# A change to a kernel

A Trainium2 kernel in Tile for eight cores. Each change is traced through the code before it is run; then its result is given, and at the end why.

## The inputs

From the reference program:

~~~python
kernel_name = 'mk_conv_seq_d1_conv_nchw256_6c61c6'
~~~

The reference program's inputs, by name, type and shape, before any split over the cores:

~~~text
x: bfloat16 [8, 256, 96, 96]
L0_conv_qkv_w: bfloat16 [768, 256]
L0_conv_qkv_b: bfloat16 [768]
L0_conv_proj_w: bfloat16 [256, 256]
L0_conv_proj_b: bfloat16 [256]
L0_conv_lpe_w: bfloat16 [256, 1, 3, 3]
L0_conv_lpe_b: bfloat16 [256]
L0_conv_lpe_scale: bfloat16 [1]
L0_conv_rpb_table: bfloat16 [529, 8]
L0_conv_ec_w: bfloat16 [1, 1, 3, 3]
L0_conv_bn1_g: bfloat16 [1]
L0_conv_bn1_b: bfloat16 [1]
L0_conv_nl_w: bfloat16 [1, 1]
L0_conv_nl_b: bfloat16 [1]
L0_conv_fr_w: bfloat16 [256, 256, 1, 1]
L0_conv_bn2_g: bfloat16 [256]
L0_conv_bn2_b: bfloat16 [256]
~~~

## The kernel

This version passes the check below. Parts that the changes do not touch are left out, as marked.

~~~python
import contextlib
import math
import numpy as np
import ml_dtypes
import concourse.bass as bass
from concourse import mybir
from concourse.libnrt import get_dma_mask_from_physical
F32 = mybir.dt.float32
BF = mybir.dt.bfloat16
ACT = mybir.ActivationFunctionType
OP = mybir.AluOpType
AX = mybir.AxisListType
GROUPS = [list(range(8))]
HW = 9216
NSAFE = 136
I32 = mybir.dt.int32
I16 = mybir.dt.int16
EPS = 1e-5
def input_shard_spec():
    return {"x": (("core_a", "core_b", "hbm"), None, None, None)}
def _consts():
    n = np.arange(96)
# ... lines 23 to 65 left out
def kernel(tc, ins, outs):
# ... lines 67 to 70 left out
    C = _consts()
    pid = nc.partition_id()
    es = contextlib.ExitStack()
    with es:
        pool = lambda name, bufs=1: es.enter_context(tc.tile_pool(name=name, bufs=bufs))
# ... lines 76 to 79 left out
        def psum_layout(**kw):
            with contextlib.ExitStack() as e3:
                pools.clear()
                for n, (banks, bufs) in kw.items():
                    pools[n] = (e3.enter_context(tc.psum_pool(name="ps_" + n, bufs=bufs)), banks)
                yield
        def PS(n="S"):
            p, banks = pools[n]
            return p.tile([128, 2, 512], F32, name="t_" + n)
        def PD(dt=F32):
            return pools["F"][0].tile([128, 512 if dt == F32 else 1024], dt, name="t_F")
        def evac(o, i):
            nc.any.tensor_copy(o, i)
        def inl(name):
            return nc.inline_tensor(C[name], name="k_" + name)[:]
        big = pool("big")
        BIG = big.tile([128, 24608], BF, name="BIG")
        x3 = x[0].rearrange("(t p) h w -> p t (h w)", p=128)
        CA = cst.tile([128, 225], BF, name="CA")
        nc.sync.dma_start(out=CA[:], in_=inl("ca"))
        IDN = CA[:, 0:128]
        DT = CA[0:96, 128:225]
        CB = cst.tile([128, 256 + 1024 + 768 + 128 + 96], BF, name="CB")
        SELM = CB[:, 0:256].rearrange("p (v c) -> p v c", v=8)
        SELR = CB[:, 256:1280].rearrange("p (v c) -> p v c", v=8)
        SELB = CB[:, 1280:2048].rearrange("p (v c) -> p v c", v=6)
        JM = CB[:, 2048:2176]
        IT = CB[0:96, 2176:2272]
        ONEF = cst.tile([128, 128], F32, name="onef")
        nc.vector.memset(ONEF[:], 1.0)
        XH = BIG[0:96, 0:12320]
        A1 = BIG[0:96, 12320:24608].rearrange("p (k c) -> p k c", c=128)
        def load_xh(t):
            for i in range(4):
                nc.sync.dma_start(
                    out=XH[:, i * 3072 : (i + 1) * 3072].rearrange("h (c w) -> h c w", w=96),
                    in_=x[0, t * 128 + i * 32 : t * 128 + (i + 1) * 32].rearrange("c h w -> h c w"))
            nc.gpsimd.memset(XH[:, 12288:12320], 0.0)
        def wload(eng, ap, n_out):
            nat = scratch(128, n_out // 128, 256)
            eng.dma_start(out=nat, in_=ap.rearrange("(n p) c -> p n c", p=128))
            return nat
        def wT(nat, n_out, name):
            nt = n_out // 128
            res = cst.tile([128, 2, n_out], BF, name=name)
            for n in range(nt):
                ps = PD(BF)
                for t in range(2):
                    nc.tensor.transpose(ps[:, t * 128 : t * 128 + 128], nat[:, n, t * 128 : (t + 1) * 128], IDN)
                nc.vector.tensor_copy(res[:, :, n * 128 : (n + 1) * 128], ps[:, 0:256].rearrange("p (t f) -> p t f", t=2))
            return res
        def vec(ap, nt, name, eng=nc.gpsimd):
            raw = cst.tile([128, nt], BF, name=name + "r")
            eng.dma_start(out=raw[:], in_=ap.rearrange("(n p) -> p n", p=128), allow_slow_non_contiguous=True)
            r = cst.tile([128, nt], F32, name=name)
            nc.vector.tensor_copy(r[:], raw[:])
            return r
        def scal(ap, n, name):
            raw = cst.tile([128, n], BF, name=name + "r")
            nc.gpsimd.dma_start(out=raw[:], in_=ap.partition_broadcast(128))
            r = cst.tile([128, n], F32, name=name)
            nc.vector.tensor_copy(r[:], raw[:])
            return r
        lay = contextlib.ExitStack()
        lay.enter_context(psum_layout(S=(2, 2), F=(1, 4)))
        t2 = nc.dram_tensor("scr_t2", [8, 529], BF)
        flag8 = small.tile([8, 1], F32, name="flag8")
        EB = cst.tile([128, 10, 144], BF, name="EB")
        LB = cst.tile([128, 10, 144], BF, name="LB")
        W = {}
        def bias_load():
# ... lines 151 to 154 left out
            JR = scratch(16, 4, 128)
            PV = scratch(1, 128)
# ... lines 157 to 160 left out
            def hank(k, dst, mr, c_lo, n):
                (nc.gpsimd, nc.sync)[k % 2].dma_start(out=dst, in_=E2[c_lo : c_lo + n, :, mr * 12 : mr * 12 + 144])
# ... lines 163 to 184 left out
        def weights_late():
# ... lines 186 to 191 left out
            lbr = cst.tile([128, 4], BF, name="lbr")
            for j in range(2):
                nc.gpsimd.dma_start(out=lbr[64 * j : 64 * j + 64, :], in_=g("lpe_b").rearrange("(n p) -> p n", p=64), allow_slow_non_contiguous=True)
            W["lbx"] = cst.tile([128, 4], F32, name="lbx")
# ... lines 196 to 199 left out
            lwr = cst.tile([96, 24], BF, name="lwr")
# ... lines 201 to 203 left out
            vb16 = cst.tile([128, 2], BF, name="vb16")
# ... lines 205 to 208 left out
                    nc.tensor.matmul(ppb[:, t : t + 1], lhsT=W["P"][:, s, t * 128 : (t + 1) * 128], rhs=vb16[:, s : s + 1],
                                     start=(s == 0), stop=(s == 1))
            nc.vector.tensor_tensor(pb[:], pb[:], ppb[:, 0:2], OP.add)
            W["DG"] = cst.tile([96, 24, 32], BF, name="DG")
# ... lines 213 to 216 left out
        def bn_coef(mean, var, gam, bet, n, nm):
            sc = small.tile([128, n], F32, name=nm + "s")
            sh = small.tile([128, n], F32, name=nm + "t")
            nc.vector.tensor_scalar(sc[:], var, EPS, None, OP.add)
            nc.scalar.activation(sc[:], sc[:], ACT.Sqrt)
            nc.vector.reciprocal(sc[:], sc[:])
            nc.vector.tensor_tensor(sc[:], sc[:], gam, OP.mult)
            nc.vector.tensor_tensor(sh[:], mean, sc[:], OP.mult)
            nc.vector.tensor_tensor(sh[:], bet, sh[:], OP.subtract)
            return sc, sh
        def stage_a1(src, dst, clo, chi):
            for c0 in range(clo, chi, 4):
                ps = PD()
                for i in range(4):
                    nc.tensor.matmul(ps[:, i * 96 : (i + 1) * 96], lhsT=src[:, (c0 + i) * 96 : (c0 + i) * 96 + 128],
                                     rhs=DT[:, 0:96], start=True, stop=True)
                evac(dst[:, 0:96, c0 : c0 + 4].rearrange("p k i -> p i k"), ps[0:96, 0:384].rearrange("p (i k) -> p i k", i=4))
        class Row:
            pass
        scr_m = nc.dram_tensor("scr_m", [96, 96], BF)
        mp = small.tile([96, 98], F32, name="mp")
        cc0 = small.tile([128, 1], F32, name="cc0")
        nc.vector.memset(mp[:], 0.0)
        def spectrum(t, fqs, AF):
            mxr = [None, None]
            Q = Row()
            def part_a(c):
                stage_a1(XH, A1, c * 64, c * 64 + 64)
                if c == 1 and t == 0:
                    load_xh(1)
            def part_b(b):
                if b == 0:
                    nc.gpsimd.memset(AF[:, HW:], 0.0)
                    for o in range(2):
                        mxr[o] = fqs.tile([128, 768], BF, name=f"mxr{o}")
# ... lines 252 to 264 left out
            def part_c():
                mm = fqs.tile([128, 2], F32, name="mm")
                nc.vector.tensor_reduce(mm[:, 0:1], mxr[0][:], AX.X, OP.max)
                nc.vector.tensor_reduce(mm[:, 1:2], mxr[1][:], AX.X, OP.min)
                inv = fqs.tile([128, 1], F32, name="inv")
                inv_b = fqs.tile([128, 1], BF, name="inv_b")
                prod = fqs.tile([128, 1], F32, name="prod")
                nc.vector.tensor_scalar_add(inv[:], mm[:, 0:1], 1e-6)
                nc.vector.reciprocal(inv[:], inv[:])
                nc.vector.tensor_copy(inv_b[:], inv[:])
                nc.vector.tensor_tensor(prod[:], inv[:], mm[:, 1:2], OP.mult)
                Q.inv_b, Q.prod = inv_b, prod
            def part_d():
                inv_b, prod = Q.inv_b, Q.prod
                pm = PD()
                for k in range(96):
                    nc.tensor.matmul(pm[:, k : k + 1], lhsT=AF[:, k * 96 : k * 96 + 128], rhs=inv_b[:], start=True, stop=True)
                nc.tensor.matmul(pm[:, 128:129], lhsT=ONEF[:], rhs=prod[:], start=True, stop=True)
                if t == 0:
                    nc.vector.tensor_copy(cc0[:], pm[:, 128:129])
                    nc.vector.tensor_copy(mp[:, 1:97], pm[0:96, 0:96])
                else:
                    nc.vector.tensor_tensor(cc0[:], cc0[:], pm[:, 128:129], OP.add)
                    nc.vector.tensor_tensor(mp[:, 1:97], mp[:, 1:97], pm[0:96, 0:96], OP.add)
            return [lambda: part_a(0), lambda: part_a(1), lambda: part_b(0), lambda: part_b(1), part_c, part_d]
        NM = Row()
        def n_conv():
            nc.vector.tensor_scalar(mp[:, 1:97], mp[:, 1:97], cc0[0:96, :], 1.0 / 256, OP.subtract, OP.mult)
            SH = small.tile([96, 3, 96], F32, name="SH")
            nc.gpsimd.dma_start(out=SH[:], in_=inl("sh"))
            T3 = small.tile([96, 3, 96], F32, name="T3")
            for a in range(3):
                nc.vector.tensor_scalar(T3[:, a, :], SH[:, 0, :], W["ec"][0:96, 3 * a : 3 * a + 1], None, OP.mult)
                for b in (1, 2):
                    nc.vector.scalar_tensor_tensor(T3[:, a, :], SH[:, b, :], W["ec"][0:96, 3 * a + b : 3 * a + b + 1],
                                                   T3[:, a, :], OP.mult, OP.add)
            pc = PD()
            for a in range(3):
                nc.tensor.matmul(pc[0:96, 0:96], lhsT=T3[:, a, :], rhs=mp[:, a : a + 96], start=(a == 0), stop=(a == 2))
            NM.conv1 = small.tile([96, 96], F32, name="conv1")
            nc.vector.tensor_copy(NM.conv1[:], pc[0:96, 0:96])
            sq = small.tile([96, 96], F32, name="sq")
            NM.st = small.tile([96, 2], F32, name="st")
            nc.vector.tensor_reduce(NM.st[:, 0:1], NM.conv1[:], AX.X, OP.add)
            nc.vector.tensor_tensor(sq[:], NM.conv1[:], NM.conv1[:], OP.mult)
            nc.vector.tensor_reduce(NM.st[:, 1:2], sq[:], AX.X, OP.add)
        def n_stats():
            pst = PD()
            nc.tensor.matmul(pst[:, 0:2], lhsT=ONEF[0:96, :], rhs=NM.st[:], start=True, stop=True)
            s1 = small.tile([128, 2], F32, name="s1")
            nc.vector.tensor_copy(s1[:], pst[:, 0:2])
            NM.s1a = small.tile([128, 8, 2], F32, name="s1a")
            with tc.collective(replica_groups=GROUPS, shared_outs=[NM.s1a[:]], sems=1, alternate_barrier_sems=True) as cc:
                inc = cc.remote_dma_broadcast_einops(NM.s1a[:], s1[:], remote_sem=cc.sems[0], repeat="R p f -> S p R f")
                cc.wait_inc(cc.sems[0], inc, acquire=[NM.s1a[:]])
        def n_bn():
            tot = small.tile([128, 2], F32, name="tot")
            nc.vector.tensor_reduce(tot[:], NM.s1a[:].rearrange("p r f -> p f r"), AX.X, OP.add)
            nc.vector.tensor_scalar(tot[:], tot[:], 1.0 / (8 * HW), None, OP.mult)
            va = small.tile([128, 1], F32, name="va")
            nc.vector.tensor_tensor(va[:], tot[:, 0:1], tot[:, 0:1], OP.mult)
            nc.vector.tensor_tensor(va[:], tot[:, 1:2], va[:], OP.subtract)
            a1, d1 = bn_coef(tot[:, 0:1], va[:], W["b1g"][:], W["b1b"][:], 1, "bn1")
            NM.le = small.tile([96, 96], F32, name="le")
            nc.vector.tensor_scalar(NM.le[:], NM.conv1[:], a1[0:96, :], d1[0:96, :], OP.mult, OP.add)
            nc.vector.tensor_scalar_max(NM.le[:], NM.le[:], 0.0)
            NM.ls = small.tile([96, 1], F32, name="ls")
            nc.vector.tensor_reduce(NM.ls[:], NM.le[:], AX.X, OP.add)
        def n_gate():
            pl = PD()
            nc.tensor.matmul(pl[:, 0:1], lhsT=ONEF[0:96, :], rhs=NM.ls[:], start=True, stop=True)
            po = small.tile([128, 1], F32, name="po")
            nc.vector.tensor_scalar(po[:], pl[:, 0:1], 1.0 / HW, None, OP.mult)
            ng = small.tile([128, 1], F32, name="ng")
            nc.scalar.activation(ng[:], po[:], ACT.Sigmoid, bias=W["nlb"][:], scale=W["nlw"][:])
            nc.vector.tensor_tensor(ng[:], ng[:], W["lsc"][:], OP.mult)
            mk = small.tile([96, 96], F32, name="mk")
            nc.scalar.activation(mk[:], NM.le[:], ACT.Sigmoid, bias=1.0, scale=-1.0)
            NM.mkb = small.tile([96, 96], BF, name="mkb")
            nc.vector.tensor_scalar(NM.mkb[:], mk[:], ng[0:96, :], None, OP.mult)
        def n_store():
            pmk = PD(BF)
            nc.tensor.transpose(pmk[0:96, 0:96], NM.mkb[:], IDN[0:96, 0:96])
            mkT = small.tile([96, 96], BF, name="mkT")
            nc.vector.tensor_copy(mkT[:], pmk[0:96, 0:96])
            nc.sync.dma_start(out=scr_m[:], in_=mkT[:])
        noise = [n_conv, n_stats, n_bn, n_gate, n_store]
        SC = 32 ** -0.5
        GRP = ((0, 3), (3, 3), (6, 2))
        scr_v = [nc.dram_tensor(f"scr_v{r}", [128, 256], BF) for r in range(8)]
        XT = BIG[0:96, :]
        XTv = BIG[0:96, 0 : 256 * 96].rearrange("p (c h) -> p c h", h=96)
        accR = small.tile([128, 144], F32, name="accR")
        accI = small.tile([128, 144], F32, name="accI")
        def make_pools(es2, nb, sfx, nvz):
            P = Row()
            op = lambda n, b: es2.enter_context(tc.tile_pool(name=n + sfx, bufs=b))
            P.pa = op("pa", 1)
            P.pr = op("pr", nb)
            P.pp = op("pp", nb)
            P.po = op("po", 4 if nb > 1 else 1)
            P.pl = op("pl", 1)
            P.n = nvz
            P.XR = {}
            P.XRA = P.pl.tile([128, 9248], BF, name="XRA")
            P.VRZ = [P.pa.tile([128, 8, 256], BF, name=f"vrz{i}") for i in range(nvz)]
            P.KBL = [P.pa.tile([128, 2, 8, 128], BF, name=f"kbl{i}") for i in range(nvz)]
            for i in range(nvz):
                nc.gpsimd.memset(P.VRZ[i][:], 0.0)
                nc.gpsimd.memset(P.KBL[i][:], 0.0)
            return P
        def qkv(r, P):
            R = Row()
            pr = P.pr
            def load():
                xi = pr.tile([128, 2, 1152], BF, name="xi")
                nc.sync.dma_start(out=xi[:], in_=x3[:, :, r * 1152 : (r + 1) * 1152])
                R.xw = pr.tile([128, 2, 8, 144], BF, name="xw")
                for t in range(2):
                    nc.gpsimd.tensor_copy(
                        R.xw[:, t].rearrange("p w (a b) -> p w a b", b=12),
                        xi[:, t].rearrange("p (a w b) -> p w a b", a=12, w=8))
                R.xr = pr.tile([128, 2, 8, 16], BF, name="xr")
                nc.gpsimd.tensor_copy(R.xr[:], R.xw[:, :, :, 128:144])
                R.Q = pr.tile([128, 2, 8, 144], BF, name="Q")
                R.K = pr.tile([128, 2, 8, 144], BF, name="K")
                R.V = pr.tile([128, 8, 256], BF, name="V")
                R.kb = P.KBL[r % P.n]
                R.vz = P.VRZ[r % P.n]
            def proj_qk(ms):
                for m in ms:
                    for w0 in range(0, 8, 2):
                        ps = PD()
                        for t in range(2):
                            nc.tensor.matmul(ps[:, 0:288], lhsT=WQ[:, t, m * 128 : (m + 1) * 128],
                                             rhs=R.xw[:, t, w0 : w0 + 2, :], start=(t == 0), stop=(t == 1))
                        dst = (R.Q if m < 2 else R.K)[:, m % 2, w0 : w0 + 2, :].rearrange("p i f -> p (i f)")
                        if m < 2:
                            nc.vector.tensor_scalar(dst, ps[:, 0:288], qb[:, m : m + 1], None, OP.add)
                        else:
                            nc.scalar.activation(dst, ps[:, 0:288], ACT.Identity, bias=qb[:, m : m + 1])
                    if m >= 2:
                        for j in range(4):
                            nc.gpsimd.tensor_copy(R.kb[32 * j : 32 * j + 32, m - 2, :, 32 * j : 32 * j + 16],
                                                  R.K[32 * j : 32 * j + 32, m - 2, :, 128:144])
            def proj_v():
                ps = PD()
                for t in range(2):
                    nc.tensor.matmul(ps[:, 0:256], lhsT=R.xr[:, t, :, :].rearrange("p w k -> p (w k)"), rhs=WQ[:, t, 512:768],
                                     start=(t == 0), stop=(t == 1))
                vt = pr.tile([128, 256], BF, name="vt")
                evac(vt[:], ps[:, 0:256])
                nc.sync.dma_start(out=scr_v[r][:], in_=vt[:])
                for j in range(4):
                    for q in range(2):
                        nc.sync.dma_start(
                            out=R.vz[32 * j : 32 * j + 16, :, q * 128 + 32 * j : q * 128 + 32 * j + 32],
                            in_=scr_v[r][:, q * 128 + 32 * j : q * 128 + 32 * j + 32].rearrange("(w k) d -> k w d", k=16))
                for i0 in range(0, 8, 2):
                    ps = PD()
                    for i in range(2):
                        for t in range(2):
                            nc.tensor.matmul(ps[:, i * 256 : (i + 1) * 256], lhsT=R.xw[:, t, i0 + i, 0:128], rhs=WQ[:, t, 512:768],
                                             start=(t == 0), stop=(t == 1))
                    evac(R.V[:, i0 : i0 + 2, :].rearrange("p i f -> p (i f)"), ps[:])
            R.load = load
            R.pieces = [proj_v, lambda: proj_qk((2, 3)), lambda: proj_qk((0, 1))]
            return R
        def scores(R, ps, s, w0, nw):
            for b in range(2):
                for w in range(nw):
                    o = ps[:, b, w * 144 : (w + 1) * 144]
                    if s < 4:
                        h = 2 * s + b
                        q, j = h // 4, h % 4
                        nc.tensor.matmul(o, lhsT=R.K[32 * j : 32 * j + 32, q, w0 + w, 0:128],
                                         rhs=R.Q[32 * j : 32 * j + 32, q, w0 + w, :], start=True, stop=True)
                    else:
                        nc.tensor.matmul(o, lhsT=R.kb[:, b, w0 + w, :], rhs=R.Q[:, b, w0 + w, :], start=True, stop=True)
        def fast_probs(R, P, w0, nw):
            nn = nw * 144
            Pt = P.pp.tile([128, 10, 3, 144], BF, name="Pt")
            st_ = Row()
            st_.Pt = Pt
            def probs(s, ps):
                pt = Pt[:, 2 * s : 2 * s + 2, 0:nw, :]
                nc.scalar.activation(pt.rearrange("p b w f -> p b (w f)"), ps[:, :, 0:nn], ACT.Exp, scale=SC)
                nc.vector.tensor_tensor(pt, pt, EB[:, 2 * s : 2 * s + 2, :].unsqueeze(2).to_broadcast([128, 2, nw, 144]), OP.mult)
            def main(q):
                pss = [PS(), PS()]
                for w in range(nw):
                    for j in range(4):
                        nc.tensor.matmul(pss[j // 2][:, j % 2, w * 144 : (w + 1) * 144],
                                         lhsT=R.K[32 * j : 32 * j + 32, q, w0 + w, 0:128],
                                         rhs=R.Q[32 * j : 32 * j + 32, q, w0 + w, :], start=True, stop=True)
                probs(2 * q, pss[0])
                probs(2 * q + 1, pss[1])
            def rest():
                ps = PS()
                scores(R, ps, 4, w0, nw)
                probs(4, ps)
            st_.main, st_.rest = main, rest
            return st_
        def safe_probs(R, P, w0, nw, OH8):
            nn = nw * 144
            Pt = P.pp.tile([128, 10, 3, 144], BF, name="Pt")
            T = P.pp.tile([128, 10, 3, 144], F32, name="T")
            Tb = P.pp.tile([128, 10, 3, 144], BF, name="Tb")
            for s in range(5):
                ps = PS()
                scores(R, ps, s, w0, nw)
                tt = T[:, 2 * s : 2 * s + 2, 0:nw, :]
                for b in range(2):
                    nc.vector.scalar_tensor_tensor(
                        tt[:, b], ps[:, b, 0:nn].rearrange("p (w f) -> p w f", f=144), SC,
                        LB[:, 2 * s + b, :].unsqueeze(1).to_broadcast([128, nw, 144]), OP.mult, OP.add)
                nc.vector.tensor_copy(Tb[:, 2 * s : 2 * s + 2, 0:nw, :], tt)
            MT = P.pp.tile([8, 3, 144], BF, name="MT")
            for w in range(nw):
                for lh in range(2):
                    mx = P.pp.tile([72, 8], F32, name="mx")
                    mr = P.pp.tile([72, 4], F32, name="mr")
                    mb = P.pp.tile([72, 8], BF, name="mxb")
                    sl = slice(lh * 72, lh * 72 + 72)
                    for q in range(2):
                        pt = PD(BF)
                        for j in range(4):
                            nc.tensor.transpose(pt[0:72, j * 128 : (j + 1) * 128], Tb[:, 4 * q + j, w, sl], IDN)
                        nc.tensor.transpose(pt[0:72, 512:640], Tb[:, 8 + q, w, sl], IDN)
                        nc.vector.tensor_reduce(mx[:, 4 * q : 4 * q + 4], pt[0:72, 0:512].rearrange("p (j k) -> p j k", j=4), AX.X, OP.max)
                        nc.vector.tensor_reduce(mr[:], pt[0:72, 512:640].rearrange("p (j k) -> p j k", j=4)[:, :, 0:16], AX.X, OP.max)
                        nc.vector.tensor_tensor(mb[:, 4 * q : 4 * q + 4], mx[:, 4 * q : 4 * q + 4], mr[:], OP.max)
                    pt = PD(BF)
                    nc.tensor.transpose(pt[0:8, 0:72], mb[:], IDN[0:72, 0:72])
                    nc.vector.tensor_copy(MT[:, w, sl], pt[0:8, 0:72])
            for h in range(8):
                pm = PD()
                nc.tensor.matmul(pm[:, 0:nn], lhsT=OH8[:, h, :], rhs=MT[:, 0:nw, :], start=True, stop=True)
                nc.vector.tensor_tensor(T[:, h, 0:nw, :], T[:, h, 0:nw, :], pm[:, 0:nn].rearrange("p (w f) -> p w f", f=144), OP.subtract)
                j = h % 4
                tr = T[32 * j : 32 * j + 32, 8 + h // 4, 0:nw, :]
                nc.vector.tensor_tensor(tr, tr, pm[32 * j : 32 * j + 32, 0:nn].rearrange("p (w f) -> p w f", f=144), OP.subtract)
            nc.scalar.activation(Pt[:, :, 0:nw, :], T[:, :, 0:nw, :], ACT.Exp)
            return Pt
        def pv(R, P, Pt, O, w0, nw, track):
            nn = nw * 144
            st_ = Row()
            sel = lambda q, w: 6 + q if (nw == 2 and w == 0) else 3 * q + w
            def sums():
                den = PD()
                num = st_.num = [PD(), PD()]
                for q in range(2):
                    for w in range(nw):
                        nc.tensor.matmul(den[:, 0:144], lhsT=SELR[:, sel(q, w), :], rhs=Pt[:, 8 + q, w, :],
                                         start=(q == 0 and w == 0), stop=False, skip_group_check=True)
                for q in range(2):
                    for w in range(nw):
                        nc.tensor.matmul(num[q][:, w * 144 : (w + 1) * 144], lhsT=R.vz[:, w0 + w, q * 128 : (q + 1) * 128],
                                         rhs=Pt[:, 8 + q, w, :], start=(w == 0), stop=False, skip_group_check=True)
                for q in range(2):
                    for w in range(nw):
                        for j in range(4):
                            nc.tensor.matmul(den[32 * j : 32 * j + 32, 0:144], lhsT=SELM[:, sel(q, w), :], rhs=Pt[:, 4 * q + j, w, :],
                                             start=False, stop=True, skip_group_check=True)
                for q in range(2):
                    for w in range(nw):
                        for j in range(4):
                            nc.tensor.matmul(num[q][32 * j : 32 * j + 32, w * 144 : (w + 1) * 144],
                                             lhsT=R.V[:, w0 + w, (4 * q + j) * 32 : (4 * q + j + 1) * 32],
                                             rhs=Pt[:, 4 * q + j, w, :], start=False, stop=True, skip_group_check=True)
                rc = st_.rc = P.pp.tile([128, 144], BF, name="rc")
                with nc.allow_low_precision(reason="softmax weights are bf16"):
                    nc.vector.reciprocal(rc[:], den[:, 0:144])
                if track:
                    nc.gpsimd.tensor_tensor(accR[:], accR[:], rc[:], OP.add)
                    zi = P.pp.tile([128, 144], F32, name="zi")
                    nc.gpsimd.tensor_scalar(zi[:], rc[:], 1e-25, None, OP.is_lt)
                    nc.gpsimd.tensor_tensor(accI[:], accI[:], zi[:], OP.add)
            def scale():
                rb = PS()
                for q in range(2):
                    for w in range(nw):
                        nc.tensor.matmul(rb[:, q, w * 144 : (w + 1) * 144], lhsT=SELB[:, 3 * q + w, :], rhs=st_.rc[:], start=True, stop=True)
                rcs = P.pp.tile([128, 2, 432], BF, name="rcs")
                nc.scalar.copy(rcs[:, :, 0:nn], rb[:, :, 0:nn])
                for q in range(2):
                    ov = O[:, q, 0:1152].rearrange("p (a w b) -> p w a b", a=12, w=8)[:, w0 : w0 + nw]
                    nc.vector.tensor_tensor(ov, st_.num[q][:, 0:nn].rearrange("p (w a b) -> p w a b", a=12, b=12),
                                            rcs[:, q, 0:nn].rearrange("p (w a b) -> p w a b", a=12, b=12), OP.mult)
            st_.sums, st_.scale = sums, scale
            return st_
        def new_o(P):
            O = P.po.tile([128, 2, 1152 + 32], BF, name="O")
            nc.gpsimd.memset(O[:, :, 1152:], 0.0)
            return O
        xb = x[0].rearrange("(b p) h w -> p b (h w)", p=32)
        def load_x(r, t, P):
            X = P.XRA[0:96, t * 4608 : (t + 1) * 4608].rearrange("p (b f) -> p b f", b=4)
            for s in range(3):
                h0, h1 = max(0, 12 * r + s - 1), min(96, 12 * r + s + 11)
                o = (h0 - (12 * r + s - 1)) * 96
                n = (h1 - h0) * 96
                if n < 1152:
                    z = 0 if o else 1056
                    nc.gpsimd.memset(X[32 * s : 32 * s + 32, :, z : z + 96], 0.0)
                nc.sync.dma_start(out=X[32 * s : 32 * s + 32, :, o : o + n], in_=xb[:, 4 * t : 4 * t + 4, h0 * 96 : h1 * 96])
            P.XR[(r, t)] = X
        def out_row(r, P, O, ahead):
            st_ = Row()
            def load():
                st_.LP = P.pl.tile([128, 4, 576 + 32], BF, name="LP")
                nc.gpsimd.memset(st_.LP[:, :, 576:], 0.0)
                st_.mb = P.pp.tile([128, 576], BF, name="mb")
                for j in range(2):
                    o = r * 1152 + j * 576
                    nc.sync.dma_start(out=st_.mb[64 * j : 64 * j + 64, :],
                                      in_=scr_m[:].rearrange("h w -> (h w)")[o : o + 576].partition_broadcast(64))
            def conv(t):
                if (r, t) not in P.XR:
                    load_x(r, t, P)
                xv = P.XR.pop((r, t)).rearrange("p b (h w) -> p b h w", w=96)
                for c in range(2):
                    pss = [PD(), PD()]
                    for B in range(2):
                        for n, dw in enumerate((0, -1, 1)):
                            c0, c1 = max(0, -dw), min(96, 96 - dw)
                            for j in range(2):
                                for i in range(2):
                                    po = pss[B][64 * j + 32 * i : 64 * j + 32 * i + 32, 0:288].rearrange("p (r w) -> p r w", w=96)
                                    h = 6 * j + 3 * c
                                    nc.tensor.matmul(po[:, :, c0:c1], lhsT=W["DG"][:, (4 * t + 2 * B + i) * 3 + dw + 1, :],
                                                     rhs=xv[:, 2 * B + i, h : h + 3, c0 + dw : c1 + dw],
                                                     start=(n == 0), stop=(n == 2), skip_group_check=True)
                    for i in range(2):
                        nc.vector.scalar_tensor_tensor(st_.LP[:, 2 * t + i, c * 288 : (c + 1) * 288], pss[i][:, 0:288],
                                                       W["lbx"][:, 2 * t + i : 2 * t + i + 1],
                                                       st_.mb[:, c * 288 : (c + 1) * 288], OP.add, OP.mult)
                if ahead and r < 7:
                    load_x(r + 1, t, P)
            def proj():
                for hl in range(6):
                    ps = PD()
                    pv_ = ps.rearrange("p (i c) -> p i c", i=2)
                    for i in range(2):
                        hh = hl + 6 * i
                        for q in range(2):
                            nc.tensor.matmul(pv_[:, i, :], lhsT=O[:, q, hh * 96 : hh * 96 + 128], rhs=W["P"][:, q, :], start=(q == 0 and i == 0),
                                             stop=False, skip_group_check=True)
                    for b in range(4):
                        nc.tensor.matmul(pv_[:, :, b * 64 : (b + 1) * 64], lhsT=st_.LP[:, b, hl * 96 : hl * 96 + 128], rhs=IDN,
                                         start=False, stop=(b == 3), skip_group_check=True)
                    hh = r * 12 + hl
                    evac(XTv[:, :, hh : hh + 7 : 6].rearrange("p c i -> p i c"), pv_[0:96])
            def first():
                load()
                conv(0)
            return [first, lambda: conv(1), proj]
        nc.gpsimd.memset(accR[:], 0.0)
        nc.gpsimd.memset(accI[:], 0.0)
        with contextlib.ExitStack() as at:
            P = make_pools(at, 2, "", 2)
            fqs = at.enter_context(tc.tile_pool(name="fqs", bufs=1))
            off = [12320]
            def scratch(np_, *dims):
                n = int(np.prod(dims))
                v = BIG[0:np_, off[0] : off[0] + n]
                off[0] += (n + 15) // 16 * 16
                if len(dims) == 2:
                    v = v.rearrange("p (a b) -> p a b", b=dims[1])
                return v
            nc.scalar.dma_start(out=t2[:], in_=g("rpb_table").rearrange("i h -> h i"), allow_slow_non_contiguous=True)
            nq = wload(nc.sync, g("qkv_w"), 768)
            qb = vec(g("qkv_b"), 6, "qb", nc.scalar)
            R = {0: qkv(0, P)}
            R[0].load()
            hl = bias_load()
            rp = scratch(8, 529)
            nc.scalar.dma_start(out=rp, in_=g("rpb_table").rearrange("i h -> (i h)").rearrange("(p f) -> p f", p=8))
            wp_ = wload(nc.scalar, g("proj_w"), 256)
            wf_ = wload(nc.scalar, g("fr_w").rearrange("a b h w -> a (b h w)"), 256)
            load_xh(0)
            WQ = wT(nq, 768, "WQ")
            for f in R[0].pieces:
                f()
            bias_compute(*hl)
            rq = small.tile([8, 4], F32, name="rq")
            nc.vector.tensor_reduce(rq[:, 0:1], rp, AX.X, OP.max)
            nc.vector.tensor_reduce(rq[:, 1:2], rp, AX.X, OP.min)
            nc.vector.tensor_scalar(rq[:, 2:3], rq[:, 0:1], 20.0, None, OP.is_le)
            nc.vector.tensor_scalar(rq[:, 3:4], rq[:, 1:2], -20.0, None, OP.is_ge)
            nc.vector.tensor_tensor(flag8[:], rq[:, 2:3], rq[:, 3:4], OP.mult)
            W["P"] = wT(wp_, 256, "WP")
            W["F"] = wT(wf_, 256, "WF")
            sp = spectrum(0, fqs, P.XRA) + spectrum(1, fqs, P.XRA)
            def row_start():
                nc.gpsimd.memset(BIG[0:96, 256 * 96 :], 0.0)
                load_x(0, 0, P)
                load_x(0, 1, P)
            side = {(0, 3): sp[0:1], (1, 0): [weights_late], (1, 3): sp[1:2], (2, 3): sp[2:3], (3, 3): sp[3:4], (4, 1): sp[4:5],
                    (4, 2): sp[5:6], (4, 3): sp[6:7], (5, 3): sp[7:8], (6, 1): sp[8:9], (6, 3): sp[9:10], (7, 1): sp[10:11],
                    (7, 2): sp[11:12] + [row_start], (7, 3): noise[0:1], (8, 1): noise[1:2], (8, 3): noise[2:3],
                    (9, 3): noise[3:4], (10, 1): noise[4:5]}
            n_out = 0
            O, fill, prev = {}, {}, None
            for gi in range(26):
                r, k = gi // 3, gi % 3
                cur = None
                def extra(pos):
                    for f in side.get((gi, pos), ()):
                        f()
                fp = pw = None
                if r < 8:
                    if k == 0:
                        O[r] = new_o(P)
                        if r < 7:
                            R[r + 1] = qkv(r + 1, P)
                            R[r + 1].load()
                    w0, nw = GRP[k]
                    fp = fast_probs(R[r], P, w0, nw)
                    cur = (r, w0, nw, fp.Pt)
                    fp.main(0)
                extra(0)
                if prev:
                    pw = pv(R[prev[0]], P, prev[3], O[prev[0]], prev[1], prev[2], True)
                    pw.sums()
                prev = cur
                todo = []
                while n_out < 24 and n_out < (gi - 9) * 24 // 16 - (gi == 10):
                    q, j = n_out // 3, n_out % 3
                    if j == 0:
                        fill[q] = out_row(q, P, O[q], True)
                    todo.append((j, fill[q][j]))
                    n_out += 1
                extra(1)
                if fp:
                    fp.main(1)
                if pw:
                    pw.scale()
                extra(2)
                if r < 7:
                    R[r + 1].pieces[k]()
                if fp:
                    fp.rest()
                extra(3)
                for j, f in todo:
                    f()
        fl = small.tile([128, 4], F32, name="fl")
        nc.vector.tensor_reduce(fl[:, 0:1], accR[:], AX.X, OP.add)
        nc.vector.tensor_reduce(fl[:, 1:2], accI[:], AX.X, OP.add)
        nc.vector.tensor_scalar(fl[:, 2:3], fl[:, 0:1], 1e20, None, OP.is_le)
        nc.vector.tensor_scalar(fl[:, 3:4], fl[:, 1:2], 0.5, None, OP.is_lt)
        nc.vector.tensor_tensor(fl[:, 0:1], fl[:, 2:3], fl[:, 3:4], OP.mult)
        pf = PD()
        nc.tensor.matmul(pf[0:1, 0:1], lhsT=fl[:, 0:1], rhs=ONEF[:, 0:1], start=True, stop=False)
        nc.tensor.matmul(pf[0:1, 0:1], lhsT=flag8[:], rhs=ONEF[0:8, 0:1], start=False, stop=True)
        fi = small.tile([1, 1], I32, name="fi")
        nc.vector.tensor_copy(fi[:], pf[0:1, 0:1])
        ok = nc.values_load(fi[0:1, 0:1], min_val=0, max_val=136)
        lay.close()
        with tc.If(ok < NSAFE):
            with contextlib.ExitStack() as at:
                at.enter_context(psum_layout(S=(2, 2), F=(1, 4)))
                P = make_pools(at, 1, "f", 1)
                OH8 = P.pa.tile([8, 8, 128], BF, name="OH8")
                nc.sync.dma_start(out=OH8[:], in_=inl("oh8"))
                for r in range(8):
                    Rr, Of = qkv(r, P), new_o(P)
                    Rr.load()
                    for f in Rr.pieces:
                        f()
                    for w0, nw in GRP:
                        pw = pv(Rr, P, safe_probs(Rr, P, w0, nw, OH8), Of, w0, nw, False)
                        pw.sums()
                        pw.scale()
                    for f in out_row(r, P, Of, False):
                        f()
        with contextlib.ExitStack() as s2:
            s2.enter_context(psum_layout(S=(2, 3), F=(1, 2)))
            Gp = s2.enter_context(tc.tile_pool(name="Gp", bufs=1, reuse_waits="tile"))
            xs = Gp.tile([128, 2, HW], BF, name="xs")
            for t in range(2):
                nc.sync.dma_start(out=xs[:, t, :], in_=x3[:, t, :])
            G = [Gp.tile([128, HW + 32], BF, name=f"G{t}") for t in range(2)]
            T2 = Gp.tile([128, 97 * 256], BF, name="T2")
            Y = T2[0:96, :].rearrange("p (k c) -> p k c", c=256)
            gt = s2.enter_context(tc.tile_pool(name="gt", bufs=4, reuse_waits="tile"))
            nb = small.tile([128, 2], F32, name="nb")
            pb20 = small.tile([128, 2], F32, name="pb20")
            pbd = small.tile([128, 2], F32, name="pbd")
            nc.vector.tensor_scalar(pb20[:], W["pb"][:], -20.0, None, OP.mult)
            nc.vector.tensor_scalar(pbd[:], W["pb"][:], 4.0 * HW, None, OP.mult)
            for t in range(2):
                nc.gpsimd.memset(G[t][:, HW:], 0.0)
            def alt(k):
                return (nc.vector.tensor_copy, nc.scalar.copy)[k % 2]
            def first(k):
                ps = PS()
                for i in range(8):
                    c = 8 * k + i
                    nc.tensor.matmul(ps[:, i // 4, (i % 4) * 97 : (i % 4 + 1) * 97], lhsT=XT[:, c * 96 : c * 96 + 128],
                                     rhs=DT[:, 0:97], start=True, stop=True)
                alt(k)(Y[:, 0:97, 8 * k : 8 * k + 8].rearrange("p k (b i) -> p b i k", b=2),
                       ps[0:96, :, 0:388].rearrange("p b (i k) -> p b i k", i=4))
            def means(t):
                pmn = PD()
                nc.tensor.matmul(pmn[:, 0:1], lhsT=Y[:, 96, t * 128 : (t + 1) * 128], rhs=DT[:, 96:97], start=True, stop=True)
                nc.vector.scalar_tensor_tensor(nb[:, t : t + 1], pmn[:, 0:1], -5.0 / HW, pb20[:, t : t + 1], OP.mult, OP.add)
            def gate(t, k):
                l0 = 8 * k
                ps = PS()
                for i in range(8):
                    nc.tensor.matmul(ps[:, i // 4, (i % 4) * 96 : (i % 4 + 1) * 96],
                                     lhsT=Y[:, l0 + i, t * 128 : (t + 1) * 128], rhs=DT[:, 0:96], start=True, stop=True)
                if k == 0:
                    nc.vector.tensor_scalar(ps[:, 0, 0:1], ps[:, 0, 0:1], pbd[:, t : t + 1], None, OP.add)
                dst = G[t][:, l0 * 96 : (l0 + 8) * 96].rearrange("p (b f) -> p b f", b=2)
                f16 = gt.tile([128, 2, 384], BF, name="f16")
                ab = gt.tile([128, 2, 384], BF, name="abh")
                if k % 3 == 2:
                    nc.scalar.copy(f16[:], ps[:, :, 0:384])
                else:
                    nc.vector.tensor_copy(f16[:], ps[:, :, 0:384])
                nc.vector.tensor_single_scalar(ab[:].bitcast(I16), f16[:].bitcast(I16), 0x7FFF, OP.bitwise_and)
                nc.scalar.activation(ab[:], ab[:], ACT.Sigmoid, bias=nb[:, t : t + 1], scale=5.0)
                (nc.gpsimd if k % 3 == 1 else nc.vector).tensor_tensor(dst, f16[:], ab[:], OP.mult)
            def block_z(b, lo, hi, eng):
                Zb = BIG[0:96, b * 12288 : (b + 1) * 12288].rearrange("p (c l) -> p c l", l=96)
                for k in range(lo, hi):
                    l0 = 8 * k
                    ps = PS()
                    for i in range(8):
                        for t in range(2):
                            nc.tensor.matmul(ps[:, i // 4, (i % 4) * 128 : (i % 4 + 1) * 128],
                                             lhsT=G[t][:, (l0 + i) * 96 : (l0 + i) * 96 + 128], rhs=W["F"][:, t, b * 128 : (b + 1) * 128],
                                             start=(t == 0), stop=(t == 1))
                    eng(k)(Zb[:, :, l0 : l0 + 8].rearrange("p c (b i) -> p b i c", b=2), ps[0:96].rearrange("p b (i c) -> p b i c", i=4))
            for k in range(16):
                first(k)
            means(0)
            for k in range(16):
                first(16 + k)
                if k >= 4:
                    gate(0, k - 4)
            means(1)
            for k in range(12):
                gate(1, k)
                if k > 1:
                    block_z(0, k - 2, k - 1, alt)
            block_z(0, 10, 12, alt)
            o4 = out.rearrange("b (t p) h w -> b t p (h w)", p=128)
            yv = [T2[:, 12416 : 12416 + HW], G[0][:, 0:HW]]
            Wv = [T2[0:96, 0:12288], BIG[0:96, 0:12288]]
            slots = {1: T2[:, 0:HW], 2: G[1][:, 0:HW], 3: T2[:, 12416 : 12416 + HW], 4: xs[:, 1, :],
                     5: BIG[:, 12320 : 12320 + HW], 6: BIG[:, 0:HW], 7: xs[:, 0, :]}
            HF = HW // 2
            gath = nc.dram_tensor("gath", [2, 128, HW], BF)
            land = [{k: gath[k - 3] if k in (3, 4) else slots[k] for k in range(1, 8)}, slots]
            def block_a(b):
                src = BIG[0:96, b * 12288 :]
                dst = Wv[b].rearrange("p (h c) -> p h c", c=128)
                for k in range(16):
                    ps = PS()
                    for i in range(8):
                        c = 8 * k + i
                        nc.tensor.matmul(ps[:, i // 4, (i % 4) * 96 : (i % 4 + 1) * 96], lhsT=src[:, c * 96 : c * 96 + 128],
                                         rhs=IT, start=True, stop=True)
                    alt(k)(dst[:, :, 8 * k : 8 * k + 8].rearrange("p k (b i) -> p b i k", b=2),
                           ps[0:96, :, 0:384].rearrange("p b (i k) -> p b i k", i=4))
            def block_f(b):
                Wb = Wv[b].rearrange("p (h c) -> p h c", c=128)
                bst = small.tile([128, 24, 6], F32, name="bst")
# ... lines 836 to 848 left out
                mv = small.tile([128, 2], F32, name=f"mv{b}")
                nc.vector.bn_aggr(mv[:], bst[:])
                return mv
            def exchange(b, mv):
                mva = small.tile([128, 8, 2], F32, name=f"mva{b}")
                with tc.collective(replica_groups=GROUPS, shared_outs=[mva[:]], sems=1, alternate_barrier_sems=True) as cc:
                    inc = cc.remote_dma_broadcast_einops(mva[:], mv[:], remote_sem=cc.sems[0], repeat="R p f -> S p R f")
                    cc.wait_inc(cc.sems[0], inc, acquire=[mva[:]])
                return mva
            def normalise(b, mva):
                msq = small.tile([128, 8], F32, name="msq")
                nc.vector.tensor_tensor(msq[:], mva[:, :, 0], mva[:, :, 0], OP.mult)
                nc.vector.tensor_tensor(msq[:], msq[:], mva[:, :, 1], OP.add)
                gm = small.tile([128, 1], F32, name="gm")
                gv = small.tile([128, 1], F32, name="gv")
                gm2 = small.tile([128, 1], F32, name="gm2")
# ... lines 865 to 874 left out
            def gather(b, ranks, parts, stats=None):
                PL = HW // parts
                dsts = [land[b][k] for k in ranks]
                mva = small.tile([128, 8, 2], F32, name=f"mvg{b}") if stats else None
                with tc.collective(replica_groups=GROUPS, shared_outs=dsts + ([mva[:]] if stats else []), sems=len(ranks) * parts + 1,
# ... lines 880 to 883 left out
                    for arm in tc.SwitchCoreId([mybir.EngineType.Pool, mybir.EngineType.SP], n=128):
# ... lines 885 to 892 left out
                        elif rk == 0:
                            sent = []
                            def store(k, src, sl):
                                st_ = nc.sync.dma_start(out=o4[k, b][:, sl], in_=src[:, sl])
                                if len(sent) > 1:
                                    tc.add_manual_dep(st_.ins, sent[-2].ins.name,
                                                      mybir.DependencyInfo(mybir.DependencyClass.Sync, mybir.DependencyReason.DATA),
                                                      reason="short queue ahead of the signals")
                                sent.append(st_)
# ... lines 902 to 914 left out
            E = mybir.EngineType
# ... lines 916 to 929 left out
def _phys():
    from concourse.libnrt import ArmIdentity
    return {a.logical: a for a in (ArmIdentity(k, n=128) for k in range(128))}
PHYS = _phys()
~~~

## The check

Each version is built for the chip and then run in the instruction-level simulator with its race detector on. The run must end, and the outputs must be finite and agree with the reference within bounds. A version can fail by a data race, a semaphore race, a deadlock, NaN or inf, wrong values, a read of memory that it has not written, or a refusal by the build. The simulator fills memory that was never written with NaN and refuses most reads of bytes that still belong to an earlier tile. Tile gives a tile its slot at its first write; tiles of one tag take their slots in the order in which the code first writes them, while other ready work may be reordered; a deadlock over slots is found when the kernel is built. The race detector takes semaphore waits and drains, with what follows from them, as order. Queue order serves between TensorE's matmuls and transposes, except in the row-tile case below; on another engine it does not order a compute instruction's write after an earlier compute instruction's read, whatever the distance. It also counts as data races, when nothing orders them, two engines on one PSUM bank and 32-partition quadrant, reads included; two matmuls from different row tiles of one tiling mode into one bank and quadrant; and two Pool instructions in which different Q7 cores both read or both write the same 16 partitions, the cores being counted from each operand's start partition. A wait on an engine's compute instruction covers its earlier compute instructions. Most reads of SBUF or PSUM bytes last written under another tensor's name are refused, padding included.

## Change 1, to the kernel above

~~~diff
--- before.py
+++ after.py
@@ -386,11 +386,6 @@
                         xi[:, t].rearrange("p (a w b) -> p w a b", a=12, w=8))
                 R.xr = pr.tile([128, 2, 8, 16], BF, name="xr")
                 nc.gpsimd.tensor_copy(R.xr[:], R.xw[:, :, :, 128:144])
-                R.Q = pr.tile([128, 2, 8, 144], BF, name="Q")
-                R.K = pr.tile([128, 2, 8, 144], BF, name="K")
-                R.V = pr.tile([128, 8, 256], BF, name="V")
-                R.kb = P.KBL[r % P.n]
-                R.vz = P.VRZ[r % P.n]
             def proj_qk(ms):
                 for m in ms:
                     for w0 in range(0, 8, 2):
@@ -408,6 +403,11 @@
                             nc.gpsimd.tensor_copy(R.kb[32 * j : 32 * j + 32, m - 2, :, 32 * j : 32 * j + 16],
                                                   R.K[32 * j : 32 * j + 32, m - 2, :, 128:144])
             def proj_v():
+                R.Q = pr.tile([128, 2, 8, 144], BF, name="Q")
+                R.K = pr.tile([128, 2, 8, 144], BF, name="K")
+                R.V = pr.tile([128, 8, 256], BF, name="V")
+                R.kb = P.KBL[r % P.n]
+                R.vz = P.VRZ[r % P.n]
                 ps = PD()
                 for t in range(2):
                     nc.tensor.matmul(ps[:, 0:256], lhsT=R.xr[:, t, :, :].rearrange("p w k -> p (w k)"), rhs=WQ[:, t, 512:768],
@@ -643,6 +643,8 @@
             wp_ = wload(nc.scalar, g("proj_w"), 256)
             wf_ = wload(nc.scalar, g("fr_w").rearrange("a b h w -> a (b h w)"), 256)
             load_xh(0)
+            R[1] = qkv(1, P)
+            R[1].load()
             WQ = wT(nq, 768, "WQ")
             for f in R[0].pieces:
                 f()
@@ -676,14 +678,16 @@
                 if r < 8:
                     if k == 0:
                         O[r] = new_o(P)
-                        if r < 7:
-                            R[r + 1] = qkv(r + 1, P)
-                            R[r + 1].load()
                     w0, nw = GRP[k]
                     fp = fast_probs(R[r], P, w0, nw)
                     cur = (r, w0, nw, fp.Pt)
                     fp.main(0)
                 extra(0)
+                if r < 7:
+                    R[r + 1].pieces[k]()
+                if r < 6 and k == 1:
+                    R[r + 2] = qkv(r + 2, P)
+                    R[r + 2].load()
                 if prev:
                     pw = pv(R[prev[0]], P, prev[3], O[prev[0]], prev[1], prev[2], True)
                     pw.sums()
@@ -701,8 +705,6 @@
                 if pw:
                     pw.scale()
                 extra(2)
-                if r < 7:
-                    R[r + 1].pieces[k]()
                 if fp:
                     fp.rest()
                 extra(3)
~~~

### Trace

1. Hunks in order.
 - Hunk 1: `load()` no longer creates `R.Q`, `R.K`, `R.V` (tags Q, K, V in `P.pr`) or binds `R.kb`, `R.vz`.
 - Hunk 2: `proj_v` makes those five instead, at its start.
 - Hunk 3: `R[1] = qkv(1, P)` and its `load()` move before `wT(nq, 768, "WQ")`; tags xi, xw, xr.
 - Hunk 4: the load at k == 0 is dropped. `R[r + 1].pieces[k]()` goes between `extra(0)` and `pw.sums()`, followed at k == 1 by `R[r + 2].load()`.
 - Hunk 5: the old call of `pieces[k]` after `extra(2)` is removed.

2. Hunks 1 and 2: does any reader of Q, K, V, kb or vz run before `proj_v`? `R.pieces = [proj_v, lambda: proj_qk((2, 3)), lambda: proj_qk((0, 1))]` puts `proj_v` first for every row, and the safe path runs the pieces in that order too. The names exist in time. `load()` itself touches none of them.

3. Hunk 3 and the new load: xw has `nb` = 2 slots. Rows 0 and 1 fill both before the loop. At gi = 1, `R[2].load()` needs row 0's slot, whose last reader is `R[0].pieces[2]`, before the loop. In the middle, r = 3, k = 1 loads row 5 into row 3's slot; row 3's last xw read was at gi = 8 (r = 2, k = 2). Row 4's xw, still needed at gi = 11, is in the other slot. The last load is r = 5, giving row 7, so every `R[r + 1]` exists for r < 7. xi and xr are read no later than xw. These tags close.

4. K and Q: K of row r+1 is first written at gi = 3r+1, Q at 3r+2. They take row r-1's slots, whose last reads are `fp.main(1)` and `fp.rest()` at gi = 3(r-1)+2. Those precede in the code. kb of the same parity is likewise written at 3r+1, after row r-1's `scores(..., 4, ...)`. Closed.

5. V: does its first write still come after the last read of the slot it takes? At gi = 3, r = 1, k = 0, and `prev` is row 0's group (6, 2). The new order is `fp.main(0)`, then `R[2].pieces[0]()` = `proj_v` of row 2, then `pw.sums()` for row 0. V has two slots, held by rows 0 and 1. Row 2's V is first written by `evac(R.V[:, i0 : i0 + 2, :]...)` and must take row 0's slot. Row 0's V is still read by `lhsT=R.V[:, w0 + w, ...]` inside that later `sums()`. A slot is released only after all accessors, so this evac waits for `sums()`. At gi = 0 nothing shows: `prev` is None and row 1 takes the free second slot.

6. Could `sums()` be reordered ahead and so release the slot? It needs `den = PD()` and two `num` tiles from tag t_F, with four buffers by `F=(1, 4)`. The code's first writes to t_F at gi = 3 are: one `ps` for xr (evacuated into `vt`, freeing its slot), four `ps` for i0 = 0, 2, 4, 6, then `den`, `num[0]`, `num[1]`. `fp.main(0)` uses tag S only, and `side` has no position 0 entry.

 The four i0 tiles are evacuated only into row 2's V, which is blocked. They fill all four buffers. Tiles of one tag are first written in code order, so `den` cannot go ahead of them and finds no free buffer.

7. The cycle closes: row 2's V waits for row 0's V to be released; that waits for the `num` matmuls of `sums()`; those follow `den` and `num` in tag t_F; they wait for an i0 `ps` buffer; that waits for its evac into row 2's V. No engine choice for `evac` alters this, as the wait is on a slot. The old placement after `pw.scale()` put `sums()` before these five tiles, so the cycle is new.

8. vz, separately: `P.VRZ[r % P.n]` with P.n = 2 gives rows 0 and 2 one tile. The DMA into `R.vz[32 * j : ...]` for row 2 now precedes row 0's `lhsT=R.vz[:, w0 + w, ...]` in the code. Tracked as ordinary dependencies, row 0's last group would read row 2's values in the remainder part. This is a wrong-value fault, reachable only if the kernel builds.

9. The omitted parts (`part_b`, `weights_late` and others) run at positions 1 to 3 and cannot free those four tiles at gi = 3. Ranking: the slot cycle is met at build time on every schedule; the vz overwrite would come after it. The forecast is a deadlock over V and t_F slots.

Verdict before the run: it deadlocks (chance of passing: 3 in 100).

### Result

The version deadlocked.

~~~text
concourse.bass_interp.DeadlockException: Deadlock detected!
Tile O_3478 (needed by I-3479, InstMemset from kernel.py::558) is waiting for a slot of tag 'O' (without tag= or offset=, a tile's tag is its name) of pool 'po' (bufs=4); all of that tag's slots are held by O_1147, O_2001, O_2811, O_398.
Tile LP_3625 (needed by I-3626, InstMemset from kernel.py::576) is waiting for a slot of tag 'LP' (without tag= or offset=, a tile's tag is its name) of pool 'pl' (bufs=1); all of that tag's slots are held by LP_3295.
Tile xw_2378 (needed by I-2379, InstTensorCopy from kernel.py::384) is waiting for a slot of tag 'xw' (without tag= or offset=, a tile's tag is its name) of pool 'pr' (bufs=2); all of that tag's slots are held by xw_1439, xw_701.
Tile xi_3748 (needed by I-3749, InstDMACopy from kernel.py::381) is waiting for a slot of tag 'xi' (without tag= or offset=, a tile's tag is its name) of pool 'pr' (bufs=2); all of that tag's slots are held by xi_2376, xi_3028.
Tile V_1170 (needed by I-1190, BassInstAnyTensorCopy from kernel.py::92) is waiting for a slot of tag 'V' (without tag= or offset=, a tile's tag is its name) of pool 'pr' (bufs=2); all of that tag's slots are held by V_231, V_421.
Tile t_F_1209 (needed by I-1212, InstMatmult from kernel.py::518) is waiting for a slot of tag 't_F' (without tag= or offset=, a tile's tag is its name) of pool 'ps_F' (bufs=4); all of that tag's slots are held by t_F_1185, t_F_1191, t_F_1197, t_F_1203.
If the tiles on a line above must be live at the same time, raise bufs= for their tag or give some of them another tag.
Core 0, ins I-1213, InstMatmult from kernel.py::518 deadlocked waiting for instruction I-1212, InstMatmult from kernel.py::518 to start in instruction I-1213
Core 0, ins I-1214, InstMatmult from kernel.py::518 deadlocked waiting for instruction I-1213, InstMatmult from kernel.py::518 to start in instruction I-1214
[cut]
~~~

## Trying a fix

Steps 5 to 7 hold: V_1170 waits on V_231 and V_421, while t_F_1185, t_F_1191, t_F_1197 and t_F_1203 keep t_F_1209 from `sums()`. Hunk 4's `pieces[k]` at k == 0 must follow `pw.sums()`, which also cures step 8's vz order. The message is cut.

~~~diff
--- before.py
+++ after.py
@@ -684,5 +684,5 @@
                     fp.main(0)
                 extra(0)
-                if r < 7:
+                if r < 7 and k > 0:
                     R[r + 1].pieces[k]()
                 if r < 6 and k == 1:
@@ -692,4 +692,6 @@
                     pw = pv(R[prev[0]], P, prev[3], O[prev[0]], prev[1], prev[2], True)
                     pw.sums()
+                if r < 7 and k == 0:
+                    R[r + 1].pieces[0]()
                 prev = cur
                 todo = []
~~~

Row r-1's last V and vz reads now precede row r+1's writes. At k == 0 the two `num` tiles stay live until `scale()`, leaving two of four t_F buffers for `proj_v`, which needs one at a time. K, Q, kb and xw still follow their last readers, and O and LP keep their old order. No tile is added. The remaining risk is a fault in the early loads that the deadlock hid. Chance of passing: 88 in 100.

The patched version passed the check.

The pass confirms the order of `pw.sums()` before row r + 1's `proj_v`, and the early loads with it; the patched version was not run on a chip. The patch cures the fault for the check and gives up only the k == 0 advance over `sums()`. "must follow `pw.sums()`" is too strong: more V and vz buffers could also separate the rows, if space allows. No run tested a hunk alone.

## Why change 1 failed

Tiles of one tag are first written in code order, which is a stated rule of the check, and Tile frees a slot only after its last accessor. So a reader that itself takes tiles from a tag cannot pass earlier tiles of that tag whose drain waits for the reader, if those tiles leave too few slots of the tag for the reader's own. Before the change, `pieces[k]` stood after `pw.scale()`, so row 0's `sums()` came before row 2's `proj_v`.

On a chip. The build stops while the instructions are being ordered, so no program exists and nothing reaches a chip.

The trace in hindsight. The forecast was right, and steps 5 to 7 decided it. Step 6's "`side` has no position 0 entry" is false: `(1, 0): [weights_late]` is one. Step 9's "run at positions 1 to 3" is false for the same reason. That entry runs at gi = 1, and gi = 3 has only `(3, 3)`, so the cycle stands.

Step 8's vz overwrite was never run by itself; it follows from the printed order. The patched version lacks it, since `pieces[0]` again follows `pw.sums()`. Step 4 is borne out too: `pieces[1]` and `pieces[2]` stay ahead of `sums()` in the patched version, and it passed.

To carry over. When a producer for a later row is moved ahead of the last reader of an earlier row, check whether its output needs that row's slot, and whether its undrained PSUM tiles leave too few slots of a tag from which that reader must still take tiles.
